# A change to a kernel

A Trainium2 kernel in Tile for eight cores. Each change is traced through the code before it is run; then its result is given, and at the end why.

## The inputs

From the reference program:

~~~python
kernel_name = 'mk_seq_postln_d1_jaxref_r4_66ff6c'
~~~

The reference program's inputs, by name, type and shape, before any split over the cores:

~~~text
L0_attn_hidden_states: bfloat16 [1, 2048, 512]
L0_attn_w_qa: bfloat16 [384, 512]
L0_attn_q_a_ln_w: bfloat16 [384]
L0_attn_w_qb: bfloat16 [3072, 384]
L0_attn_w_kva: bfloat16 [192, 512]
L0_attn_kv_a_ln_w: bfloat16 [128]
L0_attn_w_kvb: bfloat16 [4096, 128]
L0_attn_w_o: bfloat16 [512, 2048]
L0_ffn_weight: bfloat16 [512, 512]
L0_ffn_scale_weight: bfloat16 [512]
L0_ffn_bias: bfloat16 [512]
~~~

## The kernel

This version passes the check below.

~~~python
import numpy as np
import concourse.bass as bass
from concourse import mybir
F32 = mybir.dt.float32
BF16 = mybir.dt.bfloat16
ACT = mybir.ActivationFunctionType
ALU = mybir.AluOpType
AX = mybir.AxisListType
GROUPS = [list(range(8))]
def input_shard_spec():
    return {}
def _tables():
    import ml_dtypes
    inv_freq = 1.0 / 10000.0 ** (np.arange(0, 64, 2, dtype=np.float32) / 64)
    t = np.arange(2048, dtype=np.float32)
    fr = np.outer(t, inv_freq.astype(np.float32)).astype(np.float32)
    cos, sin = np.cos(fr), np.sin(fr)
    ktab = np.concatenate([cos, sin], axis=1).reshape(8, 2, 128, 64).transpose(0, 2, 1, 3).reshape(8, 128, 128)
    qtab = np.zeros((8, 2, 128, 256), np.float32)
    for i in range(8):
        rows = np.arange(256) * 8 + i
        c, s = cos[rows].T, sin[rows].T
        qtab[i] = np.concatenate([c, c, c, c], axis=0), np.concatenate([s, s, s, s], axis=0)
    k = np.arange(128)[:, None]
    j = np.arange(16)[None, :]
    mask = np.stack([(k <= 8 * j + i) for i in range(8)]).astype(np.float32)
    cmn = np.eye(128).astype(ml_dtypes.bfloat16)
    rank = np.broadcast_to(np.arange(8, dtype=np.float32)[:, None, None], (8, 128, 16))
    percore = np.concatenate([ktab, mask, rank, qtab[:, 0], qtab[:, 1]], axis=2).astype(ml_dtypes.bfloat16)
    return cmn, percore
def kernel(tc, ins, outs):
    nc = tc.nc
    cmn_np, percore_np = _tables()
    cmn_d = nc.inline_tensor(cmn_np, name="cmntab")
    percore_d = nc.inline_tensor(percore_np, name="coretab")
    x = ins["L0_attn_hidden_states"]
    w_qa, w_qb = ins["L0_attn_w_qa"], ins["L0_attn_w_qb"]
    w_kva, w_kvb, w_o = ins["L0_attn_w_kva"], ins["L0_attn_w_kvb"], ins["L0_attn_w_o"]
    q_ln, kv_ln = ins["L0_attn_q_a_ln_w"], ins["L0_attn_kv_a_ln_w"]
    f_w, f_s, f_b = ins["L0_ffn_weight"], ins["L0_ffn_scale_weight"], ins["L0_ffn_bias"]
    out = outs[0]
    FULL = 2048
    LMIN, LMAX = 2.0 ** -60, 2.0 ** 60
    SCALE = 192.0 ** -0.5
    with (
        tc.tile_pool(name="cst", bufs=1) as cst,
        tc.tile_pool(name="wrk", bufs=2) as wrk,
        tc.tile_pool(name="wr1", bufs=1) as wr1,
        tc.tile_pool(name="pp", bufs=3) as pp,
        tc.psum_pool(name="psS", bufs=4) as psS,
        tc.psum_pool(name="psO", bufs=2) as psO,
        tc.psum_pool(name="psM", bufs=1) as psM,
    ):
        xkv = cst.tile([128, 2, 512], BF16, name="xkv")
        wkva = cst.tile([128, 2, 512], BF16, name="wkva")
        cmn = cst.tile([128, 128], BF16, name="cmn")
        ident = cmn[:]
        xq = cst.tile([128, 2, 512], BF16, name="xq")
        wqa = cst.tile([128, 3, 512], BF16, name="wqa")
        ctab = cst.tile([128, 672], BF16, name="ctab")
        kt = ctab[:, 0:128].rearrange("p (b d) -> p b d", b=2)
        mk, rank_col, qcos, qsin = ctab[:, 128:144], ctab[:, 144:145], ctab[:, 160:416], ctab[:, 416:672]
        kvln = cst.tile([128, 128], BF16, name="kvln")
        qln = cst.tile([128, 3], BF16, name="qln")
        wqbn = cst.tile([128, 16, 384], BF16, name="wqbn")
        wqbp = cst.tile([128, 8, 384], BF16, name="wqbp")
        wkb = cst.tile([128, 16, 128], BF16, name="wkb")
        wvl = cst.tile([128, 2, 128], BF16, name="wvl")
        wol = cst.tile([128, 4, 256], BF16, name="wol")
        fw = cst.tile([128, 4, 512], BF16, name="fw")
        fs = cst.tile([128, 4], BF16, name="fs")
        fb = cst.tile([1, 512], BF16, name="fb")
        eps6 = cst.tile([128, 1], F32, name="eps6")
        eps5 = cst.tile([128, 1], F32, name="eps5")
        ones = cst.tile([128, 128], BF16, name="ones")
        warm = cst.tile([128, 512], BF16, name="warm")
        nc.scalar.preload_act_table_set("natural_log_exp_and_others")
        nc.vector.memset(ones[:], 1.0)
        nc.vector.memset(warm[:], 0.0)
        nc.vector.memset(eps6[:], 1e-6)
        nc.vector.memset(eps5[:], 1e-5)
        nc.sync.dma_start(out=wkva[:, 0, :], in_=w_kva[0:128, :])
        nc.sync.dma_start(out=wkva[0:64, 1, :], in_=w_kva[128:192, :])
        nc.gpsimd.dma_start(out=cmn[:], in_=cmn_d[:, :])
        nc.gpsimd.dma_start(out=kvln[:], in_=kv_ln[:].unsqueeze(0).partition_broadcast(128))
        nc.gpsimd.dma_start(out=qln[:], in_=q_ln[:].rearrange("(j p) -> p j", p=128))
        pid = nc.partition_id()
        xrow = x[0]
        xint = xrow.rearrange("(b p i) d -> i p b d", b=2, p=128, i=8)
        xblk = xrow.rearrange("(i b p) d -> i p b d", i=8, b=2, p=128)
        nc.sync.dma_start(out=xkv[:], in_=xblk[bass.ds(pid, 1)].squeeze(0))
        nc.sync.dma_start(out=wqa[:], in_=w_qa[:, :].rearrange("(j p) d -> p j d", p=128))
        nc.sync.dma_start(out=xq[:], in_=xint[bass.ds(pid, 1)].squeeze(0))
        nc.sync.dma_start(out=ctab[:], in_=percore_d[bass.ds(pid, 1)].squeeze(0))
        wqb3 = w_qb[:, :].rearrange("(h r) q -> r h q", r=192)
        wqbe = w_qb[:, :].rearrange("(p e r) q -> e r p q", e=2, r=192)
        wkvb3 = w_kvb[:, :].rearrange("(h r) q -> r h q", r=256)
        def load_heads(eng, lo, n):
            hs = slice(lo, lo + n)
            ps = slice(lo // 2, (lo + n) // 2)
            eng.dma_start(out=wqbn[:, hs, :], in_=wqb3[0:128, hs, :])
            eng.dma_start(out=wkb[:, hs, :], in_=wkvb3[0:128, hs, :])
            for e in range(2):
                eng.dma_start(out=wqbp[64 * e:64 * e + 64, ps, :], in_=wqbe[e, 128:192, ps, :])
        load_heads(nc.sync, 0, 4)
        load_heads(nc.sync, 4, 4)
        wt = psS.tile([128, 512], F32, name="S")
        for _ in range(9):
            nc.tensor.matmul(wt[:], lhsT=ones[:], rhs=warm[:], start=True, stop=True)
        def transpose_x(src, name):
            dst = cst.tile([128, 4, 256], BF16, name=name)
            for half in range(2):
                ps = psS.tile([128, 2, 256], BF16, name="S")
                for k in range(2):
                    for b in range(2):
                        c = 2 * half + k
                        nc.tensor.transpose(ps[:, k, b * 128:(b + 1) * 128], src[:, b, c * 128:(c + 1) * 128], ident)
                if half:
                    nc.scalar.copy(dst[:, 2:4], ps[:])
                else:
                    nc.vector.tensor_copy(dst[:, 0:2], ps[:])
            return dst
        wkvaT = cst.tile([128, 4, 192], BF16, name="wkvaT")
        ps = psO.tile([128, 4, 192], BF16, name="o")
        for k in range(4):
            nc.tensor.transpose(ps[:, k, 0:128], wkva[:, 0, k * 128:(k + 1) * 128], ident)
            nc.tensor.transpose(ps[:, k, 128:192], wkva[0:64, 1, k * 128:(k + 1) * 128], ident[0:64, 0:64])
        nc.vector.tensor_copy(wkvaT[:], ps[:])
        xkvT = transpose_x(xkv, "xkvT")
        kv = psO.tile([128, 2, 192], F32, name="o")
        for b in range(2):
            for k in range(4):
                nc.tensor.matmul(kv[:, b, :], lhsT=xkvT[:, k, b * 128:(b + 1) * 128], rhs=wkvaT[:, k, :],
                                 start=(k == 0), stop=(k == 3))
        ssk = wrk.tile([128, 2], F32, name="ssk")
        junk = wr1.tile([128, 128], F32, name="junk")
        for b in range(2):
            nc.scalar.activation(junk[:], kv[:, b, 0:128], ACT.Square, accum_out=ssk[:, b:b + 1])
        rk = wrk.tile([128, 2], F32, name="rk")
        nc.scalar.activation(rk[:], ssk[:], ACT.Ln, bias=eps6[:], scale=1.0 / 128)
        nc.scalar.activation(rk[:], rk[:], ACT.Exp, scale=-0.5)
        pay = cst.tile([128, 768], BF16, name="pay")
        payK = pay[:, 0:512].rearrange("p (a b k) -> p a b k", a=2, b=2)
        payV = pay[:, 512:768].rearrange("p (b v) -> p b v", b=2)
        t1 = wr1.tile([128, 2, 2, 32], F32, name="t1")
        t2 = wr1.tile([128, 2, 2, 32], F32, name="t2")
        kp = kv[:, :, 128:192].rearrange("p b (a d) -> p b a d", a=2)
        kh = wr1.tile([128, 2, 4, 32], BF16, name="kh")
        nc.vector.tensor_mul(t1[:], kp, kt[:, :, 0:32].unsqueeze(2).broadcast_to([128, 2, 2, 32]))
        nc.vector.tensor_mul(t2[:], kp, kt[:, :, 32:64].unsqueeze(2).broadcast_to([128, 2, 2, 32]))
        nc.vector.tensor_sub(kh[:, :, 0], t1[:, :, 0], t2[:, :, 1])
        nc.vector.tensor_add(kh[:, :, 1], t1[:, :, 1], t2[:, :, 0])
        nc.vector.tensor_add(kh[:, :, 2], t1[:, :, 1], t2[:, :, 0])
        nc.vector.tensor_sub(kh[:, :, 3], t2[:, :, 1], t1[:, :, 0])
        ps = psM.tile([128, 2, 128], BF16, name="m")
        for b in range(2):
            nc.tensor.transpose(ps[:, b, :], kh[:, b].rearrange("p a d -> p (a d)"), ident)
        nc.vector.tensor_copy(payK[:, 1], ps[:])
        ps = psM.tile([128, 2, 128], BF16, name="y")
        for b in range(2):
            nc.vector.scalar_tensor_tensor(payV[:, b, :], kv[:, b, 0:128], rk[:, b:b + 1], kvln[:], ALU.mult, ALU.mult)
            nc.tensor.transpose(ps[:, b, :], payV[:, b, :], ident)
        nc.vector.tensor_copy(payK[:, 0], ps[:])
        kvall = cst.tile([128, 8, 768], BF16, name="kvall")
        with tc.collective(replica_groups=GROUPS, shared_outs=[kvall[:]], sems=1) as cc:
            (recv,) = cc.sems
            inc = cc.remote_dma_broadcast_einops(kvall[:], pay[:], remote_sem=recv, repeat="R p f -> S p R f")
            with tc.issue_after(cc.last_trigger.ins):
                load_heads(nc.gpsimd, 8, 4)
                load_heads(nc.gpsimd, 12, 4)
                nc.gpsimd.dma_start(
                    out=wvl[:],
                    in_=w_kvb[:, :].rearrange("(i h r) q -> i r h q", i=8, h=2, r=256)[bass.ds(pid, 1)].squeeze(0)[128:256],
                )
                nc.gpsimd.dma_start(
                    out=wol[:],
                    in_=w_o[:, :].rearrange("(t p) (i c) -> i p t c", p=128, i=8)[bass.ds(pid, 1)].squeeze(0),
                )
                nc.gpsimd.dma_start(out=fs[:], in_=f_s[:].rearrange("(t p) -> p t", p=128))
                nc.gpsimd.dma_start(out=fb[:], in_=f_b[:].unsqueeze(0))
                nc.gpsimd.dma_start(out=fw[:], in_=f_w[:, :].rearrange("(t p) d -> p t d", p=128))
            cc.wait_inc(recv, inc, acquire=[kvall[:]])
        wqaT = cst.tile([128, 4, 384], BF16, name="wqaT")
        for j in range(3):
            ps = psS.tile([128, 4, 128], BF16, name="S")
            for k in range(4):
                nc.tensor.transpose(ps[:, k, :], wqa[:, j, k * 128:(k + 1) * 128], ident)
            (nc.vector.tensor_copy if j == 1 else nc.scalar.copy)(wqaT[:, :, j * 128:(j + 1) * 128], ps[:])
        xqT = transpose_x(xq, "xqT")
        sq = wr1.tile([128, 3, 256], BF16, name="sq")
        ssq = psM.tile([128, 256], F32, name="m")
        cqs = []
        for j in range(3):
            cq = psS.tile([128, 256], F32, name="S")
            cqs.append(cq)
            for k in range(4):
                nc.tensor.matmul(cq[:], lhsT=wqaT[:, k, j * 128:(j + 1) * 128], rhs=xqT[:, k, :],
                                 start=(k == 0), stop=(k == 3))
            nc.scalar.activation(sq[:, j], cq[:], ACT.Square)
        for j in range(3):
            nc.tensor.matmul(ssq[:], lhsT=ones[:], rhs=sq[:, j, :], start=(j == 0), stop=(j == 2))
        rq = wr1.tile([128, 256], F32, name="rq")
        nc.scalar.activation(rq[:], ssq[:], ACT.Ln, bias=eps6[:], scale=1.0 / 384)
        nc.scalar.activation(rq[:], rq[:], ACT.Exp, scale=-0.5)
        cqn = cst.tile([128, 3, 256], BF16, name="cqn")
        for j in range(3):
            nc.vector.scalar_tensor_tensor(cqn[:, j, :], cqs[j][:], qln[:, j:j + 1], rq[:], ALU.mult, ALU.mult)
        wc = cst.tile([128, 3, 16, 128], BF16, name="wc")
        wp = cst.tile([128, 3, 8, 128], BF16, name="wp")
        qn = cst.tile([128, 16, 256], BF16, name="qn")
        qp = cst.tile([128, 8, 2, 256], BF16, name="qp")
        qpv = qp[:].rearrange("d p e q -> d (p e) q")
        turn = [0]
        def bank(shape, dt, hot):
            turn[0] += 1
            names = ("m", "y") if not hot else ("m", "S", "y", "S")
            n = names[turn[0] % len(names)]
            return (psS if n == "S" else psM).tile(shape, dt, name=n)
        def proj_wp(g, hot):
            pt = bank([128, 2, 3, 128], BF16, hot)
            for p in range(2):
                for j in range(3):
                    nc.tensor.transpose(pt[:, p, j], wqbp[:, 2 * g + p, j * 128:(j + 1) * 128], ident)
            nc.vector.tensor_copy(wp[:, :, 2 * g:2 * g + 2, :].rearrange("c j p d -> c p j d"), pt[:])
        def proj_wc(h, hot):
            ps = bank([128, 3, 128], F32, hot)
            for j in range(3):
                nc.tensor.matmul(ps[:, j, :], lhsT=wqbn[:, h, j * 128:(j + 1) * 128], rhs=wkb[:, h, :], start=True,
                                 stop=True)
            (nc.vector.tensor_copy if h % 2 else nc.scalar.copy)(wc[:, :, h, :], ps[:])
        def proj_qp(g, hot):
            pe = bank([128, 2, 256], F32, hot)
            for p in range(2):
                for j in range(3):
                    nc.tensor.matmul(pe[:, p], lhsT=wp[:, j, 2 * g + p, :], rhs=cqn[:, j, :], start=(j == 0),
                                     stop=(j == 2))
            qe = wrk.tile([128, 2, 256], BF16, name="qe")
            nc.scalar.copy(qe[:], pe[:])
            for e in range(2):
                for d, tab in ((0, qcos), (1, qsin)):
                    nc.vector.tensor_mul(qp[64 * d:64 * d + 64, 2 * g:2 * g + 2, e, :], qe[64 * e:64 * e + 64],
                                         tab[64 * e:64 * e + 64].unsqueeze(1).broadcast_to([64, 2, 256]))
        def proj_qn(h, hot):
            pq = bank([128, 2, 256], F32, hot)
            for e in range(2):
                for j in range(3):
                    nc.tensor.matmul(pq[:, e, :], lhsT=wc[:, j, h + e, :], rhs=cqn[:, j, :], start=(j == 0),
                                     stop=(j == 2))
            (nc.vector.tensor_copy if (h // 2) % 2 else nc.scalar.copy)(qn[:, h:h + 2, :], pq[:])
        for g in range(2):
            proj_wp(g, True)
            for h in range(4):
                proj_wc(4 * g + h, True)
        for g in range(2):
            proj_qp(g, True)
            proj_qn(4 * g, True)
            proj_qn(4 * g + 2, True)
        woT = wr1.tile([128, 2, 512], BF16, name="Pn")
        wovl = cst.tile([128, 2, 512], BF16, name="wovl")
        wov = cst.tile([128, 16, 512], BF16, name="wov")
        fwT = cst.tile([128, 4, 512], BF16, name="fwT")
        fws = wr1.tile([128, 4, 512], BF16, name="far")
        def wo_t(h):
            ps = bank([128, 512], BF16, False)
            for t in range(4):
                nc.tensor.transpose(ps[:, t * 128:(t + 1) * 128], wol[:, t, h * 128:(h + 1) * 128], ident)
            nc.vector.tensor_copy(woT[:, h, :], ps[:])
        def wov_mm(h):
            ps = bank([128, 512], F32, False)
            nc.tensor.matmul(ps[:], lhsT=wvl[:, h, :], rhs=woT[:, h, :], start=True, stop=True)
            nc.vector.tensor_copy(wovl[:, h, :], ps[:])
        def wov_send():
            with tc.collective(replica_groups=GROUPS, shared_outs=[wov[:]], sems=1) as cc:
                (recv,) = cc.sems
                inc = cc.remote_dma_broadcast_einops(wov[:].rearrange("p (r h) d -> p r (h d)", r=8),
                                                     wovl[:].rearrange("p h d -> p (h d)"), remote_sem=recv,
                                                     repeat="R p f -> S p R f")
                cc.wait_inc(recv, inc, acquire=[wov[:]])
        def ffn_scale(t):
            nc.vector.tensor_scalar_mul(fws[:, t, :], fw[:, t, :], fs[:, t:t + 1])
        def ffn_t(k):
            ps = bank([128, 512], BF16, False)
            for t in range(4):
                nc.tensor.transpose(ps[:, t * 128:(t + 1) * 128], fws[:, t, k * 128:(k + 1) * 128], ident)
            nc.vector.tensor_copy(fwT[:, k, :], ps[:])
        fill = []
        for g in (2, 3):
            fill.append([lambda g=g: proj_wp(g, False)])
            for h in range(0, 4, 2):
                fill.append([lambda h=4 * g + h: proj_wc(h, False), lambda h=4 * g + h + 1: proj_wc(h, False)])
            fill.append([lambda g=g: proj_qp(g, False)])
            fill.append([lambda h=4 * g: proj_qn(h, False)])
            fill.append([lambda h=4 * g + 2: proj_qn(h, False)])
        fill.append([lambda: wo_t(0), lambda: wo_t(1)])
        fill.append([lambda: wov_mm(0), lambda: wov_mm(1), wov_send])
        for t in range(4):
            fill.append([lambda t=t: ffn_scale(t)])
        for t in range(4):
            fill.append([lambda t=t: ffn_t(t)])
        groups = [(1, (0, 1)), (1, (2, 3)), (0, (0, 1)), (0, (2,)), (0, (3,))]
        acc_t, o_t, oT_t, cnt_t, y_t, z_t = {}, {}, {}, {}, {}, {}
        def emit_scores(u):
            pair, quads, kb = u
            n = len(quads)
            q0 = max(0, 16 * (kb - 8 * pair))
            qs = slice(128 * pair + q0, 128 * pair + 128)
            KT = kvall[:, kb // 2, (kb % 2) * 128:(kb % 2) * 128 + 128]
            KP = kvall[:, kb // 2, 256 + (kb % 2) * 128:256 + (kb % 2) * 128 + 128]
            Ss = [psS.tile([128, 4, 128], F32, name="S") for _ in quads]
            for S, qd in zip(Ss, quads):
                nc.tensor.matmul(S[:, :, q0:], lhsT=KT, rhs=qn[:, 4 * qd:4 * qd + 4, qs], start=True, stop=False)
            for S, qd in zip(Ss, quads):
                nc.tensor.matmul(S[:, :, q0:], lhsT=KP, rhs=qpv[:, 4 * qd:4 * qd + 4, qs], start=False, stop=True)
            P = pp.tile([128, n, 4, 128], BF16, name="P%d" % n)
            for i, S in enumerate(Ss):
                nc.scalar.activation(P[:, i, :, q0:], S[:, :, q0:], ACT.Exp, scale=SCALE)
            if kb >= 8 * pair:
                Pd = P[:, :, :, q0:q0 + 16].rearrange("p g h q -> p (g h) q")
                nc.vector.tensor_mul(Pd, Pd, mk.unsqueeze(1).broadcast_to([128, 4 * n, 16]))
            return P
        def emit_pv(u, P):
            pair, quads, kb = u
            n = len(quads)
            q0 = max(0, 16 * (kb - 8 * pair))
            nkb = 8 * pair + 8
            V = kvall[:, kb // 2, 512 + (kb % 2) * 128:512 + (kb % 2) * 128 + 128]
            if kb == 0:
                acc_t[u[:2]] = wrk.tile([128, n, 4, 128], BF16, name="acc%d" % n)
                for qd in quads:
                    o_t[pair, qd] = psO.tile([128, 4, 128], F32, name="o")
            acc = acc_t[u[:2]]
            if kb == 0:
                nc.vector.tensor_copy(acc[:], P[:])
            else:
                nc.vector.tensor_add(acc[:, :, :, q0:], acc[:, :, :, q0:], P[:, :, :, q0:])
            for i, qd in enumerate(quads):
                nc.tensor.matmul(o_t[pair, qd][:, :, q0:], lhsT=V, rhs=P[:, i, :, q0:], start=(kb == 0),
                                 stop=(kb == nkb - 1), skip_group_check=True)
            if kb == nkb - 1:
                for i, qd in enumerate(quads):
                    finish_quad(pair, qd, acc[:, i])
        def o_proj(pair, oT, heads, first=False, last=False, again=False):
            if first:
                y_t[pair] = psM.tile([128, 512], F32, name="m" if again else "y")
                nc.tensor.matmul(y_t[pair][:], lhsT=ident, rhs=xq[:, pair, :], start=True, stop=False)
            for h in heads:
                nc.tensor.matmul(y_t[pair][:], lhsT=oT[:, h, :], rhs=wov[:, h, :], start=False,
                                 stop=(last and h == heads[-1]))
        def finish_quad(pair, qd, acc):
            if qd == 0:
                oT_t[pair] = wrk.tile([128, 16, 128], BF16, name="oT")
                cnt_t[pair] = wrk.tile([1, 4], F32, name="cnt")
            oT = oT_t[pair]
            tail = pair == 0 and qd == 3
            ob = o_t[pair, qd]
            if not tail:
                ob = wrk.tile([128, 4, 128], F32, name="ob")
                (nc.vector.tensor_copy if qd % 2 else nc.scalar.copy)(ob[:], o_t[pair, qd][:])
            lp = psM.tile([128, 4, 128], F32, name="m")
            nc.tensor.matmul(lp[:], lhsT=ones[:], rhs=acc, start=True, stop=True)
            lc = wrk.tile([128, 4, 128], F32, name="lc")
            nc.vector.tensor_scalar(lc[:], lp[:], LMIN, LMAX, ALU.max, ALU.min)
            ri = wrk.tile([128, 4, 128], F32, name="ri")
            nc.scalar.activation(ri[:], lc[:], ACT.Ln)
            nc.scalar.activation(ri[:], ri[:], ACT.Exp, scale=-1.0)
            bad = wr1.tile([1, 4, 128], F32, name="bad")
            nc.vector.scalar_tensor_tensor(bad[:], lp[0:1], 1.0, lc[0:1], ALU.mult, ALU.is_equal,
                                           accum_out=cnt_t[pair][:, qd:qd + 1])
            nc.vector.tensor_mul(oT[:, 4 * qd:4 * qd + 4, :], ob[:], ri[:])
            if pair == 0 and qd:
                o_proj(pair, oT, range(4 * qd - 4 if qd == 1 else 4 * qd, 4 * qd + 4), first=(qd == 1), last=(qd == 3))
            if qd == 3:
                if pair == 1:
                    o_proj(pair, oT, range(16), first=True, last=True)
                rest(pair)
                good_f = wrk.tile([1, 1], F32, name="good_f")
                nc.vector.reduce_sum(out=good_f[:], in_=cnt_t[pair][:], axis=AX.X)
                good = wrk.tile([1, 1], mybir.dt.int32, name="good")
                nc.vector.tensor_copy(good[:], good_f[:])
                z_t[pair] = z_t[pair], good
        def exact_attention(pair, oT):
            nk = 1024 * (pair + 1)
            far = wr1.tile([128, 1024], F32, name="far")
            nc.gpsimd.iota(far[:], pattern=[[1, 1024]], base=0, channel_multiplier=-8,
                           allow_small_or_imprecise_dtypes=True)
            rank_f = wrk.tile([128, 1], F32, name="rank_f")
            nc.vector.tensor_copy(rank_f[:], rank_col)
            nc.vector.tensor_scalar(far[:], far[:], rank_f[:], -3.0e38, ALU.is_gt, ALU.mult)
            for h in range(16):
                qs = slice(128 * pair, 128 * pair + 128)
                Sx = wr1.tile([128, 2048], F32, name="Sx")
                for c in range(2 * pair + 2):
                    S = psS.tile([128, 512], F32, name="S")
                    r = 2 * c
                    nc.tensor.matmul(S[:], lhsT=qn[:, h, qs], rhs=kvall[:, r:r + 2, 0:256], start=True, stop=False)
                    nc.tensor.matmul(S[:], lhsT=qpv[:, h, qs], rhs=kvall[:, r:r + 2, 256:512], start=False, stop=True)
                    dst = Sx[:, 512 * c:512 * c + 512]
                    if c >= 2 * pair:
                        nc.vector.tensor_add(dst, S[:], far[:, 512 * (c - 2 * pair):512 * (c - 2 * pair) + 512])
                    else:
                        nc.vector.tensor_copy(dst, S[:])
                m = wrk.tile([128, 1], F32, name="mx")
                nc.vector.reduce_max(out=m[:], in_=Sx[:, 0:nk], axis=AX.X)
                nc.vector.tensor_scalar_sub(Sx[:, 0:nk], Sx[:, 0:nk], m[:])
                l = wrk.tile([128, 1], F32, name="lx")
                nc.scalar.activation(Sx[:, 0:nk], Sx[:, 0:nk], ACT.Exp, scale=SCALE, accum_out=l[:])
                nc.vector.reciprocal(l[:], l[:])
                Pn = wr1.tile([128, 2048], BF16, name="Pn")
                nc.vector.tensor_scalar_mul(Pn[:, 0:nk], Sx[:, 0:nk], l[:])
                o = psO.tile([128, 4, 128], F32, name="o")
                for c in range(nk // 512):
                    tp = psM.tile([128, 4, 128], BF16, name="m")
                    for b in range(4):
                        nc.tensor.transpose(tp[:, b, :], Pn[:, 512 * c + 128 * b:512 * c + 128 * b + 128], ident)
                    PT = wrk.tile([128, 4, 128], BF16, name="PT")
                    nc.vector.tensor_copy(PT[:], tp[:])
                    for b in range(4):
                        kb = 4 * c + b
                        nc.tensor.matmul(o[:, 0, :], lhsT=kvall[:, kb // 2, 512 + (kb % 2) * 128:640 + (kb % 2) * 128],
                                         rhs=PT[:, b, :], start=(kb == 0), stop=(kb == nk // 128 - 1))
                nc.vector.tensor_copy(oT[:, h, :], o[:, 0, :])
        def layer_norm(y, o):
            st = wrk.tile([128, 6], F32, name="bnst")
            mv = wrk.tile([128, 2], F32, name="bnmv")
            rs = wrk.tile([128, 1], F32, name="bnrs")
            nc.vector.bn_stats(st[:], y)
            nc.vector.bn_aggr(mv[:], st[:])
            nc.scalar.activation(rs[:], mv[:, 1:2], ACT.Ln, bias=eps5[:])
            nc.scalar.activation(rs[:], rs[:], ACT.Exp, scale=-0.5)
            nc.vector.tensor_scalar(o[:], y, mv[:, 0:1], rs[:], ALU.subtract, ALU.mult)
        def rest(pair, again=False):
            if not again:
                z_t[pair] = wrk.tile([128, 512], BF16, name="zo")
            zo = z_t[pair][0] if again else z_t[pair]
            zp = psS.tile([128, 512], F32, name="S") if again else psM.tile([128, 512], F32, name="m")
            nc.tensor.matmul(zp[:], lhsT=ones[0:1, :], rhs=fb[:], start=True, stop=False)
            x1 = wrk.tile([128, 512], BF16, name="x1")
            layer_norm(y_t[pair][:], x1)
            nc.tensor.matmul(zp[:], lhsT=ident, rhs=x1[:], start=False, stop=False)
            ps = psS.tile([128, 4, 128], BF16, name="S")
            for k in range(4):
                nc.tensor.transpose(ps[:, k, :], x1[:, k * 128:(k + 1) * 128], ident)
            x1T = wrk.tile([128, 4, 128], BF16, name="x1T")
            nc.vector.tensor_copy(x1T[:], ps[:])
            for k in range(4):
                nc.tensor.matmul(zp[:], lhsT=x1T[:, k, :], rhs=fwT[:, k, :], start=False, stop=(k == 3))
            layer_norm(zp[:], zo)
        def deliver(pair):
            zo, good = z_t[pair]
            rv = nc.values_load(good[:], min_val=0, max_val=2048)
            with tc.If(rv < FULL):
                exact_attention(pair, oT_t[pair])
                o_proj(pair, oT_t[pair], range(16), first=True, last=True, again=True)
                rest(pair, again=True)
            zall = wr1.tile([128, 8, 512], BF16, name="zall")
            with tc.collective(replica_groups=GROUPS, shared_outs=[zall[:]], sems=1) as cc:
                (recv,) = cc.sems
                inc = cc.remote_dma_broadcast_einops(zall[:], zo[:], remote_sem=recv, repeat="R p f -> S p R f")
                cc.wait_inc(recv, inc, acquire=[zall[:]])
            nc.sync.dma_start(
                out=out[0].rearrange("(b p i) d -> b p i d", b=2, p=128, i=8)[pair], in_=zall[:]
            )
        prev = None
        for gi, (pair, quads) in enumerate(groups):
            for kb in range(8 * pair + 8):
                u = (pair, quads, kb)
                P = emit_scores(u)
                if prev is not None:
                    emit_pv(*prev)
                prev = (u, P)
                if gi == 0 or fill:
                    for _ in range(2 if gi == 0 and kb % 2 else 1):
                        for f in (fill.pop(0) if fill and not (gi == 0 and kb == 0) else ()):
                            f()
                if gi == 3 and kb == 0:
                    deliver(1)
        emit_pv(*prev)
        deliver(0)
~~~

## The check

Each version is built for the chip and then run in the instruction-level simulator with its race detector on. The run must end, and the outputs must be finite and agree with the reference within bounds. A version can fail by a data race, a semaphore race, a deadlock, NaN or inf, wrong values, a read of memory that it has not written, or a refusal by the build. The simulator fills memory that was never written with NaN and refuses most reads of bytes that still belong to an earlier tile. Tile gives a tile its slot at its first write; tiles of one tag take their slots in the order in which the code first writes them, while other ready work may be reordered; a deadlock over slots is found when the kernel is built.

## Change 1, to the kernel above

~~~diff
--- before.py
+++ after.py
@@ -407,7 +407,7 @@
                 nc.vector.reciprocal(l[:], l[:])
                 Pn = wr1.tile([128, 2048], BF16, name="Pn")
                 nc.vector.tensor_scalar_mul(Pn[:, 0:nk], Sx[:, 0:nk], l[:])
-                o = psO.tile([128, 4, 128], F32, name="o")
+                o = psS.tile([128, 4, 128], F32, name="S")
                 for c in range(nk // 512):
                     tp = psM.tile([128, 4, 128], BF16, name="m")
                     for b in range(4):
@@ -448,7 +448,7 @@
         def deliver(pair):
             zo, good = z_t[pair]
             rv = nc.values_load(good[:], min_val=0, max_val=2048)
-            with tc.If(rv < FULL):
+            with tc.If(rv < FULL, preferred_fallthrough_block=False):
                 exact_attention(pair, oT_t[pair])
                 o_proj(pair, oT_t[pair], range(16), first=True, last=True, again=True)
                 rest(pair, again=True)
@@ -472,7 +472,7 @@
                     for _ in range(2 if gi == 0 and kb % 2 else 1):
                         for f in (fill.pop(0) if fill and not (gi == 0 and kb == 0) else ()):
                             f()
-                if gi == 3 and kb == 0:
+                if gi == 2 and kb == 5:
                     deliver(1)
         emit_pv(*prev)
         deliver(0)
~~~

### Trace

1. Hunks, in order.
 - `exact_attention`: `o` moves from `psO` tag `o` (2 slots) to `psS` tag `S` (4 slots), same shape [128,4,128] F32.
 - `deliver`: `tc.If` gains `preferred_fallthrough_block=False`; no tile or index changes.
 - Main loop: `deliver(1)` moves from gi=3, kb=0 to gi=2, kb=5. This shifts its `values_load`, If block, `zall`, collective and output DMA ahead of the end of pair 0, quads 0 and 1.

2. Does `z_t[1]` hold `(zo, good)` by gi=2, kb=5? Groups 0 and 1 are pair 1, with kb 0..15. `emit_pv` runs one trip late, so u=(1,(2,3),15) is emitted at gi=2, kb=0, after that trip's scores. There `kb == nkb - 1` is 15 == 15, and `finish_quad(1,2)` and `finish_quad(1,3)` run. The latter calls `o_proj`, then `rest(1)`, then `z_t[pair] = z_t[pair], good`. Five trips later the tuple exists, and the four columns of `cnt_t[1]` were written by the four quads before the sum.

3. What is open at the new point? At kb=5, `emit_scores((0,(0,1),5))` has run, then `emit_pv` for kb=4. `o_t[0,0]` and `o_t[0,1]` were first written at kb=0's PV, emitted on trip kb=1, and get their last read at kb=7's PV. Both `psO` slots are therefore occupied across the If. With `o` left in `psO`, the block would need a slot freed only after it. The first hunk removes that request: no line in `exact_attention`, `o_proj` or `rest` now names tag `o`.

4. Does tag `S` have room? Trip kb=5 takes two S tiles, whose last reader is the `ACT.Exp` in the same `emit_scores`, ahead of the If. Inside, pair=1 gives c=0..3: four S tiles, each freed by the `tensor_add` or `tensor_copy` into `Sx`. Then `o` takes a fifth request, reusing the oldest slot, whose reader (VectorE) does not depend on `o`. `o` lives through 4 chunks of 4 matmuls and is freed by `nc.vector.tensor_copy(oT[:, h, :], o[:, 0, :])`. Head h=1 finds three slots while `o` may still be held, and its fourth S can wait for that copy, which needs only earlier work. Head 15 is the same. `rest(again=True)` holds `zp` and `ps` together, two of four. No cycle.

5. Does one bank stay one tile? [128,4,128] F32 is 2048 bytes per partition, one bank, equal to an S tile. The 16 matmuls write only `o[:, 0, :]`, with `start=(kb == 0)` and stop at kb=15. The read covers the same 128 columns. The Trainium skill's PSUM page limits a clear by the first matmul to its own bank and quadrants, so the half-built sums in the `o_t[0,*]` banks keep their bits.

6. Tags `m` and `y` have one slot each. Could either be held? `fill` has 12+2+8=22 entries; group 0 pops two on each odd kb (16) and one on even kb 2..14 (7), 23 chances, so no `bank` tile remains. `lp` and the `zp` of pair 1 were read in `finish_quad` and `rest(1)`. Pair 0's `y` opens only at its qd=1, on trip gi=3, kb=0. Inside the If, the `tp` tiles drain into `PT`, then `y_t[1]` takes `m` while `zp` uses S. Nothing collides.

7. SBUF tags. `far` and `Pn` share slots with `fws` and `woT`, last read in group 0's fill. `oT_t[0]`, `cnt_t[0]` and pair 0's `zo` are now first written after the block, easing the two-slot `wrk` tags. Live across the If are one P2 of three (kb=5) and `acc2` for pair 0, and the block requests neither tag. `oT_t[1]` and `z_t[1]` keep their slots, since one more tile per tag arrives later.

8. The collective keeps its program order on every core: KV, wov, `zall` for pair 1, `zall` for pair 0. It stays outside the If, so a core taking the branch still sends. The second `zall` reuses the one `wr1` slot after the output DMA, and the pair-0 delivery is unmoved, so the gap grows.

9. The new keyword: the printed lines do not show the signature of `tc.If`, and the Trainium skill does not say. Its name concerns which block follows the branch without a jump; condition and body are unchanged. With `rv` equal to 2048 the body is skipped either way.

10. Weighing: the riskiest access is `o` in `psS` while pair 0's sums are open. It is closed by the Exp reads that free both score tiles before the block, and by the copy to `oT`. The only remaining doubt is the unseen keyword. The forecast is a pass.

Verdict before the run: it passes the check (chance of passing: 87 in 100).

### Result

The version passed the check.

## Why change 1 passed

A near version deadlocked:

~~~text
concourse.bass_interp.DeadlockException: Deadlock detected!
Tile o_1235 (needed by I-1204, BassTileConditionalBlock from kernel.py::451) is waiting for a slot of tag 'o' (without tag= or offset=, a tile's tag is its name) of pool 'psO' (bufs=2); all of that tag's slots are held by o_1133, o_1134.
If the tiles on a line above must be live at the same time, raise bufs= for their tag or give some of them another tag.
Core 0, ins I-2398, InstRemoteDMABroadcastHostgenTriggerAnt from kernel.py::458 deadlocked waiting for instruction I-2394, InstTensorScalarPtr from kernel.py::430 to complete in instruction I-2398
[cut]
~~~

From that version to this one:

~~~diff
--- before.py
+++ after.py
@@ -408,5 +408,5 @@
                 Pn = wr1.tile([128, 2048], BF16, name="Pn")
                 nc.vector.tensor_scalar_mul(Pn[:, 0:nk], Sx[:, 0:nk], l[:])
-                o = psO.tile([128, 4, 128], F32, name="o")
+                o = psS.tile([128, 4, 128], F32, name="S")
                 for c in range(nk // 512):
                     tp = psM.tile([128, 4, 128], BF16, name="m")
~~~

The easiest place to break was the accumulator of `exact_attention`. `if gi == 2 and kb == 5:` calls `deliver(1)` after `emit_pv` for kb=4, while `o_t[0,0]` and `o_t[0,1]` still await the PV matmuls of kb 5 to 7 and the copies in `finish_quad`. They fill both slots of `psO` tag `o`. `o = psS.tile([128, 4, 128], F32, name="S")` keeps the block off that tag; the score tiles there are freed by `ACT.Exp` and, inside the block, by the copies and adds into `Sx`.

The near version differs only in that line, with `o = psO.tile([128, 4, 128], F32, name="o")`. Its message says that `o_1235`, needed by the conditional block, waits on tag `o` of `psO` (bufs=2), held by `o_1133` and `o_1134`, likely those two sums. The block is one scheduling unit, and their releases come after it. The send then waits for I-2394, likely the `layer_norm` write of `zo` inside the block.

The rule, from the code and the message: a slot request inside the block must not need a release that follows it. The passing kernel called `deliver(1)` at gi=3, kb=0, after `finish_quad` had copied both sums to `ob`.

On a chip. No chip run of this version is shown, and a pass in the simulator leaves that open.

The trace in hindsight. The forecast was right, and steps 3 and 4 decided it: both `psO` slots are occupied, and tag `S` can turn over. Recounted, the 22 `fill` entries against 23 chances, the four chunks of four matmuls and the fifth `S` request all hold. One side claim in step 7 errs in its word "now": "pair 0's `zo` are now first written after the block". `rest(0)` runs at qd=3 in the final `emit_pv`, so that `zo` already followed the block in the passing kernel; only `oT_t[0]` and `cnt_t[0]` moved. The conclusion stands. Step 9 left the unseen signature of `tc.If` open; the result settles that the build accepts `preferred_fallthrough_block`. Whether the check's inputs enter the branch body is not shown.

To carry over. When a conditional block moves into the middle of an open accumulation, list each pool tag that it requests and check that the slots can be freed without work that comes after the block.
